# A change to a kernel

A Trainium2 kernel in raw Bass. Each change is traced through the code before it is run; then its result is given, and at the end why.

## The inputs

From the reference program:

~~~python
kernel_name = 'mk_decoder_preln_d1_seqx_r8_0a0855'
~~~

The reference program's inputs, by name, type and shape:

~~~text
x: float32 [16, 64, 256]
ctx_2048: float32 [16, 64, 256]
L0_attn_norm_w: float32 [256]
L0_attn_input_proj_w: float32 [512, 256]
L0_attn_conv_w: float32 [512, 1, 4]
L0_attn_conv_b: float32 [512]
L0_attn_x_proj_w: float32 [1024, 512]
L0_attn_dt_proj_w: float32 [512, 512]
L0_attn_A_log: float32 [512]
L0_attn_out_proj_w: float32 [256, 512]
L0_xattn_Wq: float32 [64, 64]
L0_xattn_bq: float32 [64]
L0_xattn_Wk: float32 [64, 64]
L0_xattn_bk: float32 [64]
L0_xattn_Wv: float32 [64, 64]
L0_xattn_bv: float32 [64]
L0_xattn_Wo: float32 [64, 64]
L0_xattn_bo: float32 [64]
L0_ffn_w_gating: float32 [2, 256, 1024]
L0_ffn_w_linear: float32 [1024, 256]
~~~

## The kernel

This version passes the check below. Parts that the changes do not touch are left out, as marked.

~~~python
from contextlib import ExitStack
import numpy as np
import concourse.bass as bass
from concourse import mybir
P = 128
TOK, D = 1024, 256
T = 64
INNER = 512
CT = INNER // P
NT = TOK // P
HALVES = 2
HT = NT // HALVES
HN = TOK // HALVES
# ... lines 14 to 22 left out
EPS = 1e-5
MAGIC = 1.5 * 2.0 ** 23
FLT_MIN = 2.0 ** -126
DT_LO = float(np.log(np.expm1(0.001)))
DT_HI = float(np.log(np.expm1(1.0)))
DECAY_LO = float(np.exp(-10.0))
TANH_HI = float(np.tanh(5.0))
F32 = mybir.dt.float32
BF16 = mybir.dt.bfloat16
F16 = mybir.dt.float16
FP8 = mybir.dt.float8e4
ALU = mybir.AluOpType
ACT = mybir.ActivationFunctionType
AX = mybir.AxisListType.X
CW, CB, CA = 0, 4, 5
WV, WO = range(2)
# ... lines 39 to 44 stand in the diff
    ctx_v = ctx.rearrange("(t p) d -> p t d", p=P)
    out_v = out.rearrange("(t p) d -> p t d", p=P)
    with ExitStack() as es:
        def sb(name, shape, dt=F32):
            return es.enter_context(nc.sbuf_tensor(name, shape, dt))
        def sem(name):
            return es.enter_context(nc.semaphore(name))
        ps = es.enter_context(nc.psum_tensor("ps", [P, 8, 512], F32))
        X = sb("X", [P, NT, D])
        R = sb("R", [P, NT, D])
        identf = sb("identf", [P, P])
        identb = sb("identb", [P, P], BF16)
        identh = sb("identh", [P, P], F16)
        ones = sb("ones", [P, P])
        chn = sb("chn", [P, CT, 6])
        normw = sb("normw", [P, D])
        W32 = sb("W32", [P, W_END])
        W3 = sb("W3", [P, W_END], BF16)
# ... lines 63 to 72 left out
        asum = sb("asum", [P, 4])
        ws = sb("ws", [P, 4])
        rws = sb("rws", [P, 4])
        ws127 = sb("ws127", [P, 4])
        alog = sb("alog", [P, 4, CT])
        negA = sb("negA", [P, CT])
        bst = sb("bst", [P, NT, 6])
        mv = sb("mv", [P, NT, 2])
        vv = sb("vv", [P, HALVES, 2, HT])
        nhalf = sb("nhalf", [P, 2 * HT])
        rr = sb("rr", [P, HALVES, 2, HT])
        ra = sb("ra", [P, HALVES, 2, HT])
        xmw = sb("xmw", [P, HT, D])
        xqt = sb("xqt", [P, HT, D], BF16)
        am = sb("am", [P, HALVES, 3, HT])
        rc = sb("rc", [P, 2, HALVES, HT])
# ... lines 89 to 94 stand in the diff
        xpp = sb("xpp", [P, HALVES, CT, HB, TC])
        xc = sb("xc", [P, HALVES, CT, HN])
        xq = sb("xq", [P, HALVES, CT, HN], BF16)
        dtt = sb("dtt", [P, CT, HN])
        da = sb("da", [P, CT, HN])
        al = sb("al", [P, CT, HB, TS])
        bb = sb("bb", [P, CT, HN])
        uu = sb("uu", [P, CT, HB, TS])
        cc = sb("cc", [P, CT, HN])
        pp = sb("pp", [P, CT, HB, TS])
        hh = sb("hh", [P, CT, HB, TS])
        e0 = sb("e0", [P, HB, TS], BF16)
        stk = [xpp[:, h].rearrange("p c b t -> p (c b t)").bitcast(F16) for h in range(HALVES)]
        part = lambda h, n: stk[h][:, n * 2 * HG * D:(n + 1) * 2 * HG * D].rearrange(
            "p (b h t) -> p b h t", b=2, h=HG)
        zt = [pp[:, i].rearrange("p b t -> p (b t)")[:, 0:HN] for i in range(HT)]
# ... lines 111 to 122 left out
        vst = [dtt[:, 2 * i:2 * i + 2].rearrange("p b (k h d) -> p b k h d", k=2, h=HEADS) for i in range(2)]
# ... lines 124 to 134 left out
        frs = sb("frs", [P, NT])
        x3n = [bb[:, 1, i * D:(i + 1) * D] for i in range(2)]
        x3T = [bb[:, 2 + i, 0:KD * P // 4].bitcast(FP8).rearrange("p (k n) -> p k n", k=KD) for i in range(2)]
        gl = [uu[:, 3 * i].rearrange("p b t -> p (b t)")[:, 0:NHID * P // 2].bitcast(BF16).rearrange("p (h t) -> p h t", h=NHID)
              for i in range(2)]
        a8 = [uu[:, 1 + i].rearrange("p b t -> p (b t)")[:, 0:NHID * P // 4].bitcast(FP8).rearrange("p (h t) -> p h t", h=NHID)
              for i in range(2)]
        ob = bb[:, 2, P:2 * P].bitcast(BF16)
        in_x = [sem(f"in_x{h}") for h in range(HALVES)]
        in_small = sem("in_small")
        in_w = [sem(f"in_w{i}") for i in range(4)]
        in_att = sem("in_att")
        out_done = sem("out_done")
        consts = sem("consts")
        identb_ok = sem("identb_ok")
        w_abs = sem("w_abs")
# ... lines 151 to 157 stand in the diff
        dvc = sem("dvc")
        acc = sem("acc")
        plc = sem("plc")
        var_ok = sem("var_ok")
        rstd_ok = sem("rstd_ok")
        res_sc = sem("res_sc")
        res_ok = sem("res_ok")
        xq_tok = sem("xq_tok")
        am_ok = sem("am_ok")
        qt_full = sem("qt_full")
        qt_evac = sem("qt_evac")
        bc_full = sem("bc_full")
        bc_evac = sem("bc_evac")
        xo_full = sem("xo_full")
        xo_read = sem("xo_read")
        taps_ok = sem("taps_ok")
        cv_full = sem("cv_full")
        tap_ok = sem("tap_ok")
        conv_tap = sem("conv_tap")
        conv_ok = sem("conv_ok")
        xt_full = sem("xt_full")
        mx_ok = sem("mx_ok")
        xf_ok = sem("xf_ok")
        xb_full = sem("xb_full")
# ... lines 182 to 192 stand in the diff
        dec_ok = sem("dec_ok")
        al_ok = sem("al_ok")
        uT_full = sem("uT_full")
        uu_ok = sem("uu_ok")
        c_full = sem("c_full")
        th_ok = sem("th_ok")
        ccl_ok = sem("ccl_ok")
        scan_ok = sem("scan_ok")
        hm_ok = sem("hm_ok")
        hT_full = sem("hT_full")
        y_ok = sem("y_ok")
        tz_ok = sem("tz_ok")
        z_ok = sem("z_ok")
        zm_ok = sem("zm_ok")
        mz_ok = sem("mz_ok")
        zf_ok = sem("zf_ok")
# ... lines 209 to 246 left out
        def w3(first, kt, n, cols):
            return W3[:, first + kt * n + cols.start:first + kt * n + cols.stop]
        @blk.sync
        def _(sp):
            sp.dma_start(X[:, 0:HT, :], x_v[:, 0:HT, :]).then_inc(in_x[0], 16)
            sp.dma_start(normw[:], norm_w).then_inc(in_small, 16)
            sp.dma_start(identf[:], ident).then_inc(in_small, 16)
            sp.dma_start(chn[:], chan).then_inc(in_small, 16)
            sp.dma_start(W32[:, W_IN:W_DT].rearrange("p (k n) -> p k n", k=KD),
                         w_in.rearrange("(k p) n -> p k n", p=P)).then_inc(in_w[0], 16)
            sp.dma_start(X[:, HT:NT, :], x_v[:, HT:NT, :]).then_inc(in_x[1], 16)
            for i, (w, k) in enumerate([(w_dt, CT), (w_x, CT), (w_out, CT)]):
                a, b = WSPAN[i + 1]
                sp.dma_start(W32[:, a:b].rearrange("p (k n) -> p k n", k=k),
# ... lines 261 to 265 left out
            sp.wait_ge(w_tern, 4)
            sp.dma_start(W32[:, 0:4096].rearrange("p (g k n) -> p g k n", g=2, k=KD),
                         w_gate.rearrange("g (k p) n -> p g k n", p=P)).then_inc(in_f[0], 16)
            sp.dma_start(W32[:, 4096:6144].rearrange("p (k n) -> p k n", k=NHID),
# ... lines 270 to 273 left out
            for stack in kst:
                sp.dma_start(stack[3::32], zo[0:GRP, 1:2, :].to_broadcast([GRP, 2, 512]).rearrange(
                    "p b (h t) -> p b h t", h=HG)).then_inc(kone, 16)
            def keys(i, c, b):
# ... lines 278 to 283 left out
                for part, low in enumerate((0, 1, 0)):
                    sp.dma_start(kst[slot][part::4, b], qkp[slot][64 + 32 * b:96 + 32 * b, low]).then_inc(k_in[slot][b], 16)
            def queries(i, c, b):
# ... lines 287 to 289 left out
                for part, low in enumerate((0, 0, 1)):
# ... lines 291 to 346 left out
        def _(pool):
            pool.memset(ones[:], 1.0).then_inc(consts, 1)
            pool.memset(magic[:], MAGIC).then_inc(consts, 1)
            pool.memset(nhalf[:], -0.5).then_inc(consts, 1)
            pool.memset(xpp[:], 0.0).then_inc(consts, 1)
            pool.memset(nmagic[:], -MAGIC).then_inc(consts, 1)
            pool.wait_ge(consts, 3)
            def norm_powers(h):
# ... lines 355 to 358 left out
                pool.tensor_scalar(ra[:, h, 0, :], rr[:, h, 0, :], 1.0, 0.0, ALU.mult, ALU.add).then_inc(plc, 1)
                pool.wait_ge(plc, 3 * h + 1)
                pool.tensor_scalar(ra[:, h, 0, :], ra[:, h, 0, :], 1.0, 1.0, ALU.mult, ALU.add).then_inc(plc, 1)
                pool.tensor_tensor(ra[:, h, 1, :], mv[:, h * HT:(h + 1) * HT, 0], rr[:, h, 0, :],
                                   ALU.mult).then_inc(plc, 1)
                pool.wait_ge(plc, 3 * h + 3)
                pool.tensor_scalar(ra[:, h, 1, :], ra[:, h, 1, :], -1.0, 0.0, ALU.mult, ALU.add).then_inc(res_sc, 1)
            norm_powers(0)
            pool.wait_ge(in_small, 48)
            for ct in range(CT):
                for k in range(4):
                    pool.tensor_scalar(taps[:, ct, k], identf[:], chn[:, ct, CW + k:CW + k + 1], 0.0, ALU.mult,
                                       ALU.add).then_inc(taps_ok, 1)
            pool.memset(al[:], 0.0).then_inc(consts, 1)
            pool.memset(uu[:], 0.0).then_inc(consts, 1)
            pool.memset(e0[:, :, 1:TS], 0.0).then_inc(consts, 1)
            pool.memset(e0[:, :, 0:1], 1.0).then_inc(consts, 1)
            pool.wait_ge(consts, 9)
            norm_powers(1)
# ... lines 378 to 386 stand in the diff
            pool.wait_ge(cv_full, DVE_CT + CT)
            pool.memset(zo[:, 0], 0.0).then_inc(zo_ok, 1)
            pool.memset(zo[:, 1], 1.0).then_inc(zo_ok, 1)
            for stack in (*qst, *kst):
                pool.memset(stack, 0.0).then_inc(zo_ok, 1)
            power(0)
            def rotate(qk, i, c):
                j, slot = 2 * i + c, c % 2
                pool.wait_ge(qk_read[qk], j + 1)
                if not (isinstance(j, int) and j < 1):
                    pool.wait_ge(qk_lo[qk], j)
                    pool.wait_ge(qk_hi[qk], j)
                pool.tensor_tensor(rot[qk], tqk[qk][:, 0], tqk[qk][:, 1], ALU.add).then_inc(qk_add[qk], 1)
                pool.wait_ge(qk_add[qk], 2 * j + 1)
                pool.tensor_tensor(rot[qk], rot[qk], bct[:, qk], ALU.add).then_inc(qk_add[qk], 1)
# ... lines 402 to 419 left out
            pool.wait_ge(z_ok, CT * HALVES)
# ... lines 421 to 442 left out
            pool.tensor_copy(w8g[:].rearrange("p g k n -> p (g k n)"), W32[:, 0:4096], saturate=False).then_inc(f8_ok, 1)
            pool.wait_ge(in_f[1], 16)
            pool.tensor_copy(w8l[:].rearrange("p k n -> p (k n)"), W32[:, 4096:6144], saturate=False).then_inc(f8_ok, 1)
            for n, (a, b) in enumerate(FSPAN):
# ... lines 447 to 449 left out
        def _(act):
            acn = [0]
            def link(ins):
                acn[0] += 1
                ins.then_inc(acc, 1)
                act.wait_ge(acc, acn[0])
            def absum(i):
                a, b = WSPAN[i]
                act.wait_ge(in_w[i], 16)
                act.activation(W3[:, a:b], W32[:, a:b], ACT.Abs, accum_out=asum[:, i:i + 1]).then_inc(w_abs, 1)
            def round_w(i):
                a, b = WSPAN[i]
                act.wait_ge(w_scale, i + 1)
                act.activation(W32[:, a:b], W32[:, a:b], ACT.Identity, bias=magic[:, 0:1],
                               scale=rws[:, i:i + 1]).then_inc(w_rounded[i], 1)
            def tokens(h):
# ... lines 466 to 468 left out
                act.activation(xqT[:], ps[:, 0, :].bitcast(BF16).rearrange("p (k n) -> p k n", k=KD),
                               ACT.Copy).then_inc(qt_evac, 1)
# ... lines 471 to 473 left out
                act.activation(scb[:], ps[:, 1, :], ACT.Copy, scale=ws127[:, 0:1]).then_inc(bc_evac, 1)
            def residual(h):
                act.wait_ge(res_sc, h + 1)
                for t in range(h * HT, (h + 1) * HT):
                    act.activation(R[:, t], X[:, t], ACT.Identity, bias=ra[:, h, 1, t % HT:t % HT + 1],
                                   scale=ra[:, h, 0, t % HT:t % HT + 1]).then_inc(res_ok, 1)
            def first_taps():
                for ct in range(DVE_CT, CT):
                    act.wait_ge(xo_read, ct + 1)
                    act.activation(xc[:, 0, ct].rearrange("p (b t) -> p b t", t=T), xpp[:, 0, ct, :, 0:T], ACT.Identity,
                                   bias=chn[:, ct, CB:CB + 1], scale=chn[:, ct, CW:CW + 1]).then_inc(tap_ok, 1)
            def convolved(h, cts):
                for ct in cts:
                    act.wait_ge(cv_full, DVE_CT * h + ct + 1)
                    act.activation(xc[:, h, ct], ps[:, CONV[h] + ct % 2, :], ACT.Identity,
                                   bias=chn[:, ct, CB:CB + 1]).then_inc(conv_ok, 1)
            def rounded_x(h, i):
                act.wait_ge(mx_ok, h + 1)
                act.activation(xc[:, h, i], ps[:, 4 + i, :], ACT.Identity, bias=magic[:, 0:1],
                               scale=rc[:, 0, h, i:i + 1]).then_inc(xf_ok, 1)
            def integers(dst, bank, full, i, done):
                act.wait_ge(*full)
                act.activation(dst[:, :, i * P:(i + 1) * P], ps[:, bank, :].rearrange("p (c t) -> p c t", c=CT),
# ... lines 497 to 516 stand in the diff
                    act.wait_ge(hm_ok, CT * h)
                act.activation(al[:, ct, :, 1:TS], ps[:, 4 + ct, :].rearrange("p (b t) -> p b t", t=T), ACT.Exp,
                               scale=negA[:, ct:ct + 1]).then_inc(dec_ok, 1)
            def scan_input(h, ct):
                act.wait_ge(uT_full, CT * h + ct + 1)
                if h:
                    act.wait_ge(hm_ok, CT * h)
                act.activation(uu[:, ct, :, 1:TS], ps[:, 4 + ct, :].rearrange("p (b t) -> p b t", t=T),
                               ACT.Copy).then_inc(uu_ok, 1)
            def tanh_c(h, i):
                act.wait_ge(c_full, CT * h + i + 1)
                if h:
                    act.wait_ge(z_ok, CT * h)
                act.activation(cc[:, i], ps[:, 4 + i, :], ACT.Tanh, scale=sxw[:, h, 1, i:i + 1]).then_inc(th_ok, 1)
            def tanh_y(h, i):
                act.wait_ge(y_ok, CT * h + i + 1)
                act.activation(zt[i], cc[:, i], ACT.Tanh, scale=0.5).then_inc(tz_ok, 1)
            def rounded_z(h, i):
                act.wait_ge(mz_ok, h + 1)
                act.activation(zt[i], zt[i], ACT.Identity, bias=magic[:, 0:1],
                               scale=rc[:, 1, h, i:i + 1]).then_inc(zf_ok, 1)
# ... lines 538 to 545 left out
                rounded_x(h, 3)
            def quantise_z(h):
                rounded_z(h, 0)
                rounded_z(h, 1)
                turned_z(h, 0)
                rounded_z(h, 2)
                turned_z(h, 1)
                rounded_z(h, 3)
                turned_z(h, 2)
                turned_z(h, 3)
            def scan_inputs(h):
                decay(h, 0)
                decay(h, 1)
                scan_input(h, 0)
                decay(h, 2)
                scan_input(h, 1)
# ... lines 562 to 569 stand in the diff
            first_taps()
            absum(2)
# ... lines 572 to 602 stand in the diff
            act.preload_act_table(ACT.Exp)
            convolved(1, (0, 1))
            for i in range(HT):
                tanh_c(0, i)
            residual(0)
            convolved(1, (2, 3))
            for i in range(HT):
# ... lines 610 to 627 stand in the diff
                tanh_c(1, i)
            for i in range(HT):
                tanh_y(1, i)
            quantise_z(1)
            def high(qk, i, c):
                j, slot = 2 * i + c, c % 2
                act.wait_ge(qk_add[qk], 2 * j + 2)
                if not (isinstance(j, int) and j < 2):
                    k = i + c // 2
                    for b in range(2):
                        act.wait_ge(st_in[slot][b], 16 * 4 * k)
                        act.wait_ge(k_in[slot][b], 16 * 3 * k)
                act.activation(qkp[slot][:, 0, qk], rot[qk], ACT.Copy).then_inc(qk_hi[qk], 1)
            def values(i, c):
                j, slot = 2 * i + c, c % 2
                act.wait_ge(v_full, j + 1)
# ... lines 644 to 648 left out
                for b in range(2):
                    last = act.activation(vst[slot][:, b, :, :, 0:HD], v[:, 0:2, b], ACT.Copy)
                last.then_inc(v_read, 1)
            def maxima(i, c, b):
# ... lines 653 to 656 left out
                act.activation(mT[b], ps[0:GRP, 7, 0:D].bitcast(F16), ACT.Copy).then_inc(mt_read, 1)
            def exps(j, u, q):
# ... lines 659 to 661 left out
                act.activation(pt[2 * (u % 2) + q], ps[:, 2 + 2 * q:4 + 2 * q, :], ACT.Exp).then_inc(e_ok, 1)
            def weighted(j, b):
# ... lines 664 to 666 left out
                act.activation(oS[b], ps[:, 6, :], ACT.Copy).then_inc(o_read, 1)
            def back(j):
# ... lines 669 to 671 left out
                act.activation(attT, ps[:, 7, 0:D], ACT.Copy).then_inc(at_read, 1)
# ... lines 673 to 710 left out
            def turn_x3(j, c):
                act.activation(x3T[c % 2], ps[:, 0, 0:D].rearrange("p (k n) -> p k n", k=KD), ACT.Copy,
# ... lines 713 to 728 left out
            def output(j):
# ... lines 730 to 732 left out
                act.activation(ob, ps[:, 5, 0:D], ACT.Copy).then_inc(y_read, 1)
# ... lines 734 to 745 left out
        def _(dve):
            chain = [0]
            def link(ins):
                chain[0] += 1
                ins.then_inc(dvc, 1)
                dve.wait_ge(dvc, chain[0])
            def norm(h):
# ... lines 753 to 756 left out
                link(last)
                for t in range(h * HT, (h + 1) * HT):
                    last = dve.bn_aggr(mv[:, t], bst[:, t])
                link(last)
                dve.tensor_scalar(vv[:, h, 0], mv[:, tiles, 1], EPS, None, ALU.add)
                dve.tensor_scalar(vv[:, h, 1], mv[:, tiles, 1], 1.0 + EPS, EPS * EPS, ALU.mult,
                                  ALU.add).then_inc(var_ok, 1)
            def centre_tokens(h):
                if h == 0:
                    dve.wait_ge(in_small, 48)
                for i in range(HT):
                    last = dve.scalar_tensor_tensor(xmw[:, i], X[:, h * HT + i], mv[:, h * HT + i, 0:1], normw[:],
                                                    ALU.subtract, ALU.mult)
                link(last)
            def largest_token(h):
                link(dve.tensor_reduce(am[:, h, 0], xmw[:], AX, ALU.max, apply_absolute_value=True))
                dve.wait_ge(rstd_ok, h + 1)
                link(dve.tensor_tensor(am[:, h, 0], am[:, h, 0], rr[:, h, 1], ALU.mult))
                dve.tensor_scalar(am[:, h, 0], am[:, h, 0], EPS, None, ALU.max).then_inc(am_ok, 1)
                dve.wait_ge(am_ok, h + 1)
                link(dve.reciprocal(qs[:, h, 0], am[:, h, 0]))
                link(dve.scalar_tensor_tensor(qs[:, h, 1], qs[:, h, 0], 127.0, rr[:, h, 1], ALU.mult, ALU.mult))
            def round_tokens(h):
                for i in range(HT):
                    last = dve.tensor_scalar(xmw[:, i], xmw[:, i], qs[:, h, 1, i:i + 1], MAGIC, ALU.mult, ALU.add)
                link(last)
                if h:
                    dve.wait_ge(qt_full, h)
                dve.tensor_scalar(xqt[:], xmw[:], MAGIC, None, ALU.subtract).then_inc(xq_tok, 1)
            def scale_w(i):
                count = (W_DT - W_IN, W_X - W_DT, W_OUT - W_X, W_END - W_OUT)[i] * P
                dve.wait_ge(w_sum, i + 1)
                bank = 7 if i < 2 else 2
                link(dve.tensor_scalar(ws[:, i:i + 1], ps[:, bank, 64 * i:64 * i + 1], 1.0 / count, EPS, ALU.mult, ALU.add))
                dve.tensor_scalar(ws127[:, i:i + 1], ws[:, i:i + 1], 1.0 / 127.0, None, ALU.mult)
# ... lines 792 to 798 stand in the diff
                else:
                    dve.tensor_scalar(W3[:, a:b], W3[:, a:b], 1.0, -1.0, ALU.min, ALU.max).then_inc(w_tern, 1)
            def scaled_input(h):
                dve.wait_ge(bc_evac, h + 1)
                for ct in range(CT):
                    dve.wait_ge(xo_full, CT * h + ct + 1)
                    dve.tensor_tensor(xpp[:, h, ct, :, 2:2 + T], ps[:, 2 + ct % 2, :].rearrange("p (b t) -> p b t", t=T),
                                      scb[:].rearrange("p (b t) -> p b t", t=T), ALU.mult).then_inc(xo_read, 1)
            def convolve():
                for k in (1, 2, 3):
                    for ct in range(DVE_CT, CT):
                        if k == 1:
                            dve.wait_ge(tap_ok, ct - DVE_CT + 1)
                        else:
                            dve.wait_ge(conv_tap, (k - 2) * (CT - DVE_CT) + ct - DVE_CT + 1)
# ... lines 814 to 819 stand in the diff
                    last = dve.tensor_reduce(am[:, h, 1, i:i + 1], ps[:, 4 + i, :], AX, ALU.max,
                                             apply_absolute_value=True)
                link(last)
                link(dve.tensor_scalar(am[:, h, 1], am[:, h, 1], EPS, None, ALU.max))
# ... lines 824 to 846 stand in the diff
            def scans(h, cts=range(CT)):
                flat = lambda a: a[:, ct].rearrange("p b t -> p (b t)")
                if h:
                    dve.wait_ge(zq_ok, CT * h)
                for ct in cts:
                    dve.wait_ge(dec_ok, CT * h + ct + 1)
                    dve.tensor_scalar(al[:, ct, :, 1:TS], al[:, ct, :, 1:TS], DECAY_LO, None, ALU.max).then_inc(al_ok, 1)
                    dve.wait_ge(al_ok, CT * h + ct + 1)
                    dve.tensor_tensor_scan(flat(pp), flat(al), e0[:].rearrange("p b t -> p (b t)"), 0.0, ALU.mult,
                                           ALU.add).then_inc(scan_ok, 1)
                    dve.wait_ge(uu_ok, CT * h + ct + 1)
                    dve.tensor_tensor_scan(flat(hh), flat(uu), flat(al), 0.0, ALU.add, ALU.mult).then_inc(scan_ok, 1)
                    dve.wait_ge(scan_ok, 2 * (CT * h + ct + 1))
                    dve.scalar_tensor_tensor(da[:, ct].rearrange("p (b t) -> p b t", t=T), pp[:, ct, :, 1:TS], FLT_MIN,
                                             hh[:, ct, :, 1:TS], ALU.is_ge, ALU.mult).then_inc(hm_ok, 1)
            def gate(h, i):
                dve.wait_ge(hT_full, CT * h + i + 1)
                dve.wait_ge(ccl_ok, CT * h + i + 1)
                dve.tensor_tensor(cc[:, i], ps[:, 4 + i, :], cc[:, i], ALU.mult).then_inc(y_ok, 1)
            def silu(h, i):
                dve.wait_ge(tz_ok, CT * h + i + 1)
                dve.scalar_tensor_tensor(zt[i], zt[i], 1.0, cc[:, i], ALU.add, ALU.mult).then_inc(z_ok, 1)
# ... lines 869 to 871 left out
            def largest_z(h):
# ... lines 873 to 878 left out
                link(dve.tensor_scalar(am[:, h, 2], am[:, h, 2], 0.5, EPS, ALU.mult, ALU.max))
                link(dve.reciprocal(rc[:, 1, h], am[:, h, 2]))
                dve.tensor_scalar(sco[:, h], am[:, h, 2], ws127[:, 3:4], None, ALU.mult)
                dve.tensor_scalar(rc[:, 1, h], rc[:, 1, h], 63.5, None, ALU.mult).then_inc(mz_ok, 1)
            def add_output(h, tiles=range(HT)):
                dve.wait_ge(mz_ok, h + 1)
                dve.wait_ge(res_ok, HT * (h + 1))
                for i in tiles:
                    dve.wait_ge(xo_full, CT * (HALVES + h) + i + 1)
                    t = h * HT + i
                    dve.scalar_tensor_tensor(R[:, t], ps[:, 2 + i % 2, 0:D], sco[:, h, i:i + 1], R[:, t], ALU.mult,
                                             ALU.add).then_inc(xo_read, 1)
# ... lines 891 to 893 left out
            def moments(j):
                dve.bn_aggr(nmv[:], nst[:]).then_inc(n_ag, 1)
                dve.wait_ge(n_ag, j + 1)
                dve.tensor_scalar(nve[:], nmv[:, 1:2], EPS, None, ALU.add).then_inc(n_ve, 1)
            def normalise(j):
# ... lines 899 to 902 left out
                dve.tensor_scalar(x1n, tile, nmv[:, 0:1], nrs[0][:], ALU.subtract, ALU.mult).then_inc(x1n_ok, 1)
            def cossin(qk, j):
# ... lines 905 to 908 left out
                dve.tensor_tensor(tqk[qk], ps[:, bank, :].rearrange("p (a t) -> p a t", a=2), ropet[:],
                                  ALU.mult).then_inc(qk_read[qk], 1)
            norm(0)
            centre_tokens(0)
            largest_token(0)
            round_tokens(0)
            dve.tensor_copy(identb[:], identf[:])
            dve.tensor_copy(identh[:], identf[:]).then_inc(identb_ok, 1)
            scale_w(0)
            ternary(0)
            dve.wait_ge(consts, 4)
            scaled_input(0)
            scale_w(1)
            convolve()
            norm(1)
# ... lines 924 to 929 stand in the diff
            link(dve.scalar_tensor_tensor(alog[:, 3, :], chn[:, :, CA], 0.0, alog[:, 2, :], ALU.max, ALU.add))
# ... lines 931 to 939 stand in the diff
                dve.tensor_scalar(xmw[:, qk], ropet[:, 0], attb[:, 2 * qk:2 * qk + 1], None,
                                  ALU.mult).then_inc(bias_ok, 1)
                dve.wait_ge(bias_ok, 2 * qk + 1)
# ... lines 943 to 949 stand in the diff
            scans(0, (2, 3))
            for i in range(HT):
                clip_c(0, i)
# ... lines 953 to 960 stand in the diff
            dve.wait_ge(n_st, 1)
            moments(0)
            scan_inputs(1)
            add_output(0, (2, 3))
            normalise(0)
            scans(1, (0,))
            scans(1, (1,))
            cossin(1, 0)
            dve.wait_ge(xo_read, CT * (HALVES + 1))
            stats(1)
            dve.wait_ge(n_st, 2)
            scans(1, (2,))
            moments(1)
            cossin(0, 0)
            scans(1, (3,))
# ... lines 976 to 996 left out
            def divide(j, b):
# ... lines 998 to 1003 left out
                dve.tensor_tensor(att[:, :, 64 * b:64 * b + 64].rearrange("p q (h d) -> p q h d", h=HEADS),
                                  w[:, :, :, 0:HD],
                                  rec[:].rearrange("p (q h a) -> p q h a", q=2, a=1).to_broadcast([P, 2, HEADS, HD]),
                                  ALU.mult).then_inc(nm_read, 1)
            def residual(j):
                tile = R[:, bass.ds(j, 1), :].rearrange("p a d -> p (a d)")
                dve.wait_ge(wo_full, j + 1)
                dve.scalar_tensor_tensor(tile, ps[:, 7, 0:D], bo2[:], tile, ALU.add, ALU.add).then_inc(x2_ok, 1)
# ... lines 1012 to 1016 left out
            dve.wait_ge(xo_read, CT * 2 * HALVES)
            dve.wait_ge(bo_full, 1)
            dve.tensor_scalar(bo2[:], ps[:, 7, 0:1], attb[:, BO:BO + 1], None, ALU.add).then_inc(x2_ok, 1)
            def variances(a, b):
# ... lines 1021 to 1027 left out
                dve.tensor_scalar(fve[:, a:b], fmv[:, a:b, 1], EPS, None, ALU.add).then_inc(f_ve, 1)
# ... lines 1029 to 1071 left out
            def normalise3(j, c):
                if not (isinstance(j, int) and j < 2):
                    dve.wait_ge(x3_full, j - 1)
                dve.tensor_scalar(x3n[c % 2], token(j), fmv[:, bass.ds(j, 1), 0], frs[:, bass.ds(j, 1)], ALU.subtract,
                                  ALU.mult).then_inc(x3n_ok, 1)
            def add(j):
                dve.wait_ge(y_read, j + 1)
                dve.tensor_tensor(token(j), ob, token(j), ALU.add).then_inc(y_done, 1)
            def feed(i, c, last=9):
# ... lines 1081 to 1093 left out
                dve.tensor_tensor(a8[c % 2], ps[:, up:up + 2, :].rearrange("p a (h t) -> p (a h) t", t=P), gl[c % 2],
                                  ALU.mult, saturate=False).then_inc(up_read, 1)
                if not first:
                    add(j - 1)
# ... lines 1098 to 1112 left out
            add(NT - 1)
        @blk.tensor
        def _(pe):
            def weight_sum(i):
                pe.wait_ge(w_abs, i + 1)
                if i:
                    pe.wait_ge(w_scale, i)
                bank = 7 if i < 2 else 2
                pe.matmul(ps[:, bank, 64 * i:64 * i + 1], ones[:], asum[:, i:i + 1], start=True,
                          stop=True).then_inc(w_sum, 1)
            def broadcast(bank, src, full):
                for i in range(HT):
                    last = pe.matmul(ps[:, bank, i * P:(i + 1) * P], src[:, i:i + 1].to_broadcast([P, P]), identf[:],
# ... lines 1126 to 1143 left out
                    if h:
                        pe.wait_ge(y_ok, CT * (h - 1) + i + 1)
                    tile_major(ps[:, 4 + i, :], xc[:, h], i, xt_full)
            def back_x(h, i):
                pe.wait_ge(xf_ok, CT * h + i + 1)
                for ct in range(CT):
                    last = pe.transpose(ps[:, 4 + i, ct * P:(ct + 1) * P], xc[:, h, i, ct * P:(ct + 1) * P], identf[:])
                last.then_inc(xb_full, 1)
            def project(h, i, first, n, c0, full):
                for k in range(CT):
                    last = pe.matmul(ps[:, 4 + i, :], xq[:, h, k, i * P:(i + 1) * P], w3(first, k, n, slice(c0, c0 + INNER)),
                                     start=k == 0, stop=k == CT - 1)
                last.then_inc(full, 1)
            def project_dt(h, i):
                pe.wait_ge(xq_ok, CT * h + i + 1)
                project(h, i, W_DT, INNER, 0, dt_full)
# ... lines 1160 to 1176 stand in the diff
                for ct in range(CT):
                    pe.wait_ge(dec_ok, CT * h + ct + 1)
                    channel_major(ct, bb, uT_full)
            def project_c(h, i):
                pe.wait_ge(uu_ok, CT * h + i + 1)
                project(h, i, W_X, 2 * INNER, INNER, c_full)
            def tokens_h(h):
                pe.wait_ge(hm_ok, CT * (h + 1))
                for i in range(HT):
                    pe.wait_ge(th_ok, CT * h + i + 1)
                    tile_major(ps[:, 4 + i, :], da, i, hT_full)
            def back_z(h, i):
                pe.wait_ge(zf_ok, CT * h + i + 1)
                if h == 0 and i < 2:
                    pe.wait_ge((qt_evac, bc_evac)[i], HALVES)
                elif h == 0:
# ... lines 1193 to 1208 left out
            def project_in(h, cts=range(CT)):
                pe.wait_ge(w_tern, 1)
                pe.wait_ge(qt_evac, h + 1)
                for ct in cts:
                    if CT * h + ct >= 2:
                        pe.wait_ge(xo_read, CT * h + ct - 1)
                    for k in range(KD):
                        last = pe.matmul(ps[:, 2 + ct % 2, :], w3(W_IN, k, INNER, slice(ct * P, ct * P + P)),
                                         xqT[:, k, :], start=k == 0, stop=k == KD - 1)
                    last.then_inc(xo_full, 1)
# ... lines 1219 to 1230 left out
            def project_out(h, tiles=range(HT)):
                pe.wait_ge(w_tern, 4)
                for i in tiles:
                    pe.wait_ge(zq_ok, CT * h + i + 1)
                    if h == 0 and i < 2:
                        pe.wait_ge(conv_ok, CT * HALVES)
                    else:
                        pe.wait_ge(xo_read, CT * (HALVES + h) + i - 1)
# ... lines 1239 to 1242 left out
            bank7 = [(zq_ok, CT * HALVES)]
            def take(reader, value):
                pe.wait_ge(*bank7[0])
                bank7[0] = (reader, value)
            def project_qk(qk, i, c):
# ... lines 1248 to 1257 left out
                pe.wait_ge(ctxt_in[slot], 16 * (i + c // 2 + 1))
                for r in range(2):
                    for k, src in enumerate((x1n, ctxt[slot])):
                        last = pe.matmul(ps[64 * k:64 * k + 64, bank, r * D:(r + 1) * D], attqk[:, k, qk, r], src,
                                         start=True, stop=True)
                last.then_inc(qk_full[qk], 1)
            pe.wait_ge(consts, 1)
            weight_sum(0)
            transpose_tokens(0)
            project_in(0)
            weight_sum(1)
            convolve(0, range(DVE_CT))
            pe.wait_ge(w_scale, 2)
            pe.wait_ge(xo_read, CT)
            weight_sum(2)
            tokens_x(0)
# ... lines 1274 to 1290 stand in the diff
            convolve(1, (2, 3))
            tokens_h(0)
            tokens_x(1)
            steps(1)
# ... lines 1295 to 1302 stand in the diff
            for i in range(HT):
                project_c(1, i)
            pe.wait_ge(in_att, 64)
            for qk in (1, 0):
                project_qk(qk, 0, 0)
            tokens_h(1)
            project_qk(1, 0, 1)
            project_qk(0, 0, 1)
            for i in range(HT):
                back_z(1, i)
            project_out(1)
            def values(i, c):
                j, slot = 2 * i + c, c % 2
                take(v_read, j + 1)
                pe.wait_ge(ctxv_in, 16 * (j + 1))
# ... lines 1318 to 1504 left out
def rope_tables():
# ... lines 1506 to 1509 left out
    c = np.ones((HD, D), np.float32)
# ... lines 1511 to 1560 left out
~~~

## The check

Each version is built for the chip and then run in the instruction-level simulator with its race detector on. The run must end, and the outputs must be finite and agree with the reference within bounds. A version can fail by a data race, a semaphore race, a deadlock, NaN or inf, wrong values, a read of memory that it has not written, or a refusal by the build. The simulator fills memory that was never written with NaN and refuses most reads of bytes that still belong to an earlier tile.

## Change 1, to the kernel above

~~~diff
--- before.py
+++ after.py
@@ -39,6 +39,7 @@
 BV, BO = 4, 5
 W_IN, W_DT, W_X, W_OUT = 0, 1024, 3072, 7168
 W_END = 8192
+WCH = 512
 WSPAN = [(W_IN, W_DT), (W_DT, W_X), (W_X, W_OUT), (W_OUT, W_END)]
 def decoder(nc, x, ctx, w_in, w_dt, w_x, w_out, chan, norm_w, att_qk, att_w, att_b, rope, ident, w_gate, w_lin, out):
     x_v = x.rearrange("(t p) d -> p t d", p=P)
@@ -89,6 +90,8 @@
         qs = sb("qs", [P, HALVES, 2, HT])
         sco = sb("sco", [P, HALVES, HT])
         sxw = sb("sxw", [P, HALVES, 2, HT])
+        lim1 = sb("lim1", [P, 4])
+        lim = sb("lim", [P, HALVES, 4, HT])
         xqT = sb("xqT", [P, KD, HN], BF16)
         scb = sb("scb", [P, HN])
         taps = sb("taps", [P, CT, 4, P])
@@ -151,7 +154,7 @@
         w_sum = sem("w_sum")
         w_scale = sem("w_scale")
         w_rounded = [sem(f"w_rounded{i}") for i in range(4)]
-        plw = sem("plw")
+        plw = [None, None, sem("plw2"), sem("plw3")]
         w_tern = sem("w_tern")
         a_ok = sem("a_ok")
         na_ok = sem("na_ok")
@@ -182,11 +185,9 @@
         xq_ok = sem("xq_ok")
         dt_full = sem("dt_full")
         exp_ok = sem("exp_ok")
-        dt_read = sem("dt_read")
         dcl_ok = sem("dcl_ok")
         dt_ok = sem("dt_ok")
         b_full = sem("b_full")
-        b_read = sem("b_read")
         bcl_ok = sem("bcl_ok")
         u_ok = sem("u_ok")
         dtT_full = sem("dtT_full")
@@ -378,9 +379,16 @@
             for i in (2, 3):
                 a, b = WSPAN[i]
                 pool.wait_ge(w_scale, i + 1)
-                pool.tensor_scalar(W32[:, a:b], W32[:, a:b], rws[:, i:i + 1], MAGIC, ALU.mult, ALU.add).then_inc(plw, 1)
-                pool.wait_ge(plw, i - 1)
-                pool.tensor_scalar(W3[:, a:b], W32[:, a:b], 1.0, -MAGIC, ALU.mult, ALU.add).then_inc(w_rounded[i], 1)
+                for n, k in enumerate(range(a, b, WCH)):
+                    pool.tensor_scalar(W32[:, k:k + WCH], W32[:, k:k + WCH], rws[:, i:i + 1], MAGIC, ALU.mult,
+                                       ALU.add).then_inc(plw[i], 1)
+                    if k > a:
+                        pool.wait_ge(plw[i], n)
+                        pool.tensor_scalar(W3[:, k - WCH:k], W32[:, k - WCH:k], 1.0, -MAGIC, ALU.mult,
+                                           ALU.add).then_inc(w_rounded[i], 1)
+                pool.wait_ge(plw[i], n + 1)
+                pool.tensor_scalar(W3[:, b - WCH:b], W32[:, b - WCH:b], 1.0, -MAGIC, ALU.mult,
+                                   ALU.add).then_inc(w_rounded[i], 1)
             def power(j):
                 pool.wait_ge(n_ve, j + 1)
                 pool.tensor_tensor(nrs[0][:], nve[:], nhalf[:, 0:1], ALU.pow).then_inc(n_rs, 1)
@@ -497,20 +505,12 @@
                                ACT.Identity, bias=nmagic[:, 0:1]).then_inc(done, 1)
             def turned_x(h, i):
                 integers(xq[:, h], 4 + i, (xb_full, CT * h + i + 1), i, xq_ok)
-            def read_dt(h, i):
-                act.wait_ge(dt_full, CT * h + i + 1)
-                if h:
-                    act.wait_ge(u_ok, CT * h)
-                act.activation(dtt[:, i], ps[:, 4 + i, :], ACT.Copy, scale=sxw[:, h, 0, i:i + 1]).then_inc(dt_read, 1)
             def exp_dt(h, i):
                 act.wait_ge(dcl_ok, CT * h + i + 1)
-                act.activation(dtt[:, i], dtt[:, i], ACT.Exp).then_inc(exp_ok, 1)
+                act.activation(dtt[:, i], dtt[:, i], ACT.Exp, scale=sxw[:, h, 0, i:i + 1]).then_inc(exp_ok, 1)
             def ln_dt(h, i):
                 act.wait_ge(exp_ok, CT * h + i + 1)
                 act.activation(dtt[:, i], dtt[:, i], ACT.Ln, bias=ones[:, 0:1]).then_inc(dt_ok, 1)
-            def read_b(h, i):
-                act.wait_ge(b_full, CT * h + i + 1)
-                act.activation(bb[:, i], ps[:, 4 + i, :], ACT.Copy, scale=sxw[:, h, 1, i:i + 1]).then_inc(b_read, 1)
             def decay(h, ct):
                 act.wait_ge(dtT_full, CT * h + ct + 1)
                 if h:
@@ -562,8 +562,13 @@
                 decay(h, 3)
                 scan_input(h, 2)
                 scan_input(h, 3)
+            act.preload_act_table_set("natural_log_exp_and_others")
+            act.wait_ge(consts, 2)
+            act.wait_ge(in_small, 48)
+            link(act.activation(alog[:, 0, :], chn[:, :, CA], ACT.Abs))
+            link(act.activation(alog[:, 1, :], alog[:, 0, :], ACT.Exp, scale=-1.0))
+            act.activation(alog[:, 2, :], alog[:, 1, :], ACT.Ln, bias=ones[:, 0:1]).then_inc(a_ok, 1)
             absum(0)
-            act.wait_ge(consts, 2)
             round_w(0)
             tokens(0)
             absum(1)
@@ -572,31 +577,15 @@
             round_w(1)
             convolved(0, range(DVE_CT))
             absum(3)
-            act.preload_act_table_set("natural_log_exp_and_others")
-            act.wait_ge(in_small, 48)
-            link(act.activation(alog[:, 0, :], chn[:, :, CA], ACT.Abs))
-            link(act.activation(alog[:, 1, :], alog[:, 0, :], ACT.Exp, scale=-1.0))
-            act.activation(alog[:, 2, :], alog[:, 1, :], ACT.Ln, bias=ones[:, 0:1]).then_inc(a_ok, 1)
             act.wait_ge(consts, 9)
             quantise_x(0)
-            read_dt(0, 0)
             turned_x(0, 2)
-            read_dt(0, 1)
             turned_x(0, 3)
-            read_dt(0, 2)
-            exp_dt(0, 0)
-            exp_dt(0, 1)
-            read_dt(0, 3)
             tokens(1)
-            read_b(0, 0)
-            exp_dt(0, 2)
-            ln_dt(0, 0)
-            read_b(0, 1)
-            exp_dt(0, 3)
-            ln_dt(0, 1)
-            read_b(0, 2)
-            ln_dt(0, 2)
-            read_b(0, 3)
+            for i in range(HT):
+                exp_dt(0, i)
+                if i:
+                    ln_dt(0, i - 1)
             ln_dt(0, 3)
             act.wait_ge(na_ok, 1)
             scan_inputs(0)
@@ -610,18 +599,15 @@
                 tanh_y(0, i)
             residual(1)
             quantise_x(1)
-            read_dt(1, 0)
             turned_x(1, 2)
-            read_dt(1, 1)
             turned_x(1, 3)
-            read_dt(1, 2)
-            read_dt(1, 3)
             quantise_z(0)
             act.preload_act_table_set("natural_log_exp_and_others")
             for i in range(HT):
                 exp_dt(1, i)
-                read_b(1, i)
-                ln_dt(1, i)
+                if i:
+                    ln_dt(1, i - 1)
+            ln_dt(1, 3)
             scan_inputs(1)
             act.preload_act_table(ACT.Exp)
             for i in range(HT):
@@ -792,7 +778,7 @@
                 dve.reciprocal(rws[:, i:i + 1], ws[:, i:i + 1]).then_inc(w_scale, 1)
             def ternary(i):
                 a, b = WSPAN[i]
-                dve.wait_ge(w_rounded[i], 1)
+                dve.wait_ge(w_rounded[i], 1 if i < 2 else (WSPAN[i][1] - WSPAN[i][0]) // WCH)
                 if i < 2:
                     link(dve.tensor_scalar(W3[:, a:b], W32[:, a:b], MAGIC, 1.0, ALU.subtract, ALU.min))
                     dve.tensor_scalar(W3[:, a:b], W3[:, a:b], -1.0, None, ALU.max).then_inc(w_tern, 1)
@@ -814,6 +800,11 @@
                         v = xc[:, 0, ct].rearrange("p (b t) -> p b t", t=T)
                         dve.scalar_tensor_tensor(v, xpp[:, 0, ct, :, k:k + T], chn[:, ct, CW + k:CW + k + 1], v,
                                                  ALU.mult, ALU.add).then_inc(conv_ok if k == 3 else conv_tap, 1)
+            def limits():
+                dve.wait_ge(w_scale, 3)
+                for k, (w, value) in enumerate(((1, DT_HI), (1, DT_LO), (2, 5.0), (2, -5.0))):
+                    last = dve.tensor_scalar(lim1[:, k:k + 1], rws[:, w:w + 1], value, None, ALU.mult)
+                link(last)
             def largest_x(h):
                 for i in range(HT):
                     dve.wait_ge(xt_full, CT * h + i + 1)
@@ -824,23 +815,36 @@
                 link(dve.reciprocal(rc[:, 0, h], am[:, h, 1]))
                 for k in range(2):
                     dve.tensor_scalar(sxw[:, h, k], am[:, h, 1], ws127[:, 1 + k:2 + k], None, ALU.mult)
-                dve.tensor_scalar(rc[:, 0, h], rc[:, 0, h], 127.0, None, ALU.mult).then_inc(mx_ok, 1)
+                link(dve.tensor_scalar(rc[:, 0, h], rc[:, 0, h], 127.0, None, ALU.mult))
+                dve.tensor_tensor(lim[:, h], rc[:, 0, h].rearrange("p (a i) -> p a i", a=1).to_broadcast([P, 4, HT]),
+                                  lim1[:].rearrange("p (k a) -> p k a", a=1).to_broadcast([P, 4, HT]),
+                                  ALU.mult).then_inc(mx_ok, 1)
             def clip_dt(h, i):
-                dve.wait_ge(dt_read, CT * h + i + 1)
-                dve.tensor_scalar(dtt[:, i], dtt[:, i], DT_HI, DT_LO, ALU.min, ALU.max).then_inc(dcl_ok, 1)
+                dve.wait_ge(dt_full, CT * h + i + 1)
+                if h:
+                    dve.wait_ge(dtT_full, CT * h)
+                dve.tensor_scalar(dtt[:, i], ps[:, 4 + i, :], lim[:, h, 0, i:i + 1], lim[:, h, 1, i:i + 1], ALU.min,
+                                  ALU.max).then_inc(dcl_ok, 1)
             def clip_b(h, i):
-                dve.wait_ge(b_read, CT * h + i + 1)
-                dve.tensor_scalar(bb[:, i], bb[:, i], 5.0, -5.0, ALU.min, ALU.max).then_inc(bcl_ok, 1)
+                dve.wait_ge(b_full, CT * h + i + 1)
+                if h:
+                    dve.wait_ge(uT_full, CT * h)
+                dve.tensor_scalar(bb[:, i], ps[:, 4 + i, :], lim[:, h, 2, i:i + 1], lim[:, h, 3, i:i + 1], ALU.min,
+                                  ALU.max).then_inc(bcl_ok, 1)
             def times_dt(h, i):
                 dve.wait_ge(bcl_ok, CT * h + i + 1)
                 dve.wait_ge(dt_ok, CT * h + i + 1)
-                dve.tensor_tensor(bb[:, i], bb[:, i], dtt[:, i], ALU.mult).then_inc(u_ok, 1)
+                dve.scalar_tensor_tensor(bb[:, i], bb[:, i], sxw[:, h, 1, i:i + 1], dtt[:, i], ALU.mult,
+                                         ALU.mult).then_inc(u_ok, 1)
+            def clips(h):
+                clip_dt(h, 0)
+                for i in range(HT):
+                    if i + 1 < HT:
+                        clip_dt(h, i + 1)
+                    clip_b(h, i)
             def scan_inputs(h):
-                clip_b(h, 0)
-                for i in range(1, HT):
-                    clip_b(h, i)
-                    times_dt(h, i - 1)
-                times_dt(h, HT - 1)
+                for i in range(HT):
+                    times_dt(h, i)
             def clip_c(h, i):
                 dve.wait_ge(th_ok, CT * h + i + 1)
                 dve.tensor_scalar(cc[:, i], cc[:, i], TANH_HI, -TANH_HI, ALU.min, ALU.max).then_inc(ccl_ok, 1)
@@ -924,6 +928,7 @@
             centre_tokens(1)
             ternary(1)
             scale_w(2)
+            limits()
             largest_x(0)
             scale_w(3)
             dve.wait_ge(a_ok, 1)
@@ -931,9 +936,14 @@
             dve.tensor_scalar(negA[:], alog[:, 3, :], -1.0, None, ALU.mult).then_inc(na_ok, 1)
             largest_token(1)
             round_tokens(1)
+            clip_dt(0, 0)
+            clip_dt(0, 1)
+            clip_dt(0, 2)
             ternary(2)
+            clip_dt(0, 3)
             for i in range(HT):
-                clip_dt(0, i)
+                clip_b(0, i)
+            scaled_input(1)
             dve.wait_ge(xq_tok, HALVES)
             dve.wait_ge(in_att, 64)
             for qk in range(2):
@@ -943,7 +953,6 @@
                 dve.scalar_tensor_tensor(bct[:, qk], ropet[:, 1], attb[:, 2 * qk + 1:2 * qk + 2], xmw[:, qk],
                                          ALU.mult, ALU.add).then_inc(bias_ok, 1)
             scan_inputs(0)
-            scaled_input(1)
             dve.wait_ge(consts, 9)
             scans(0, (0, 1))
             ternary(3)
@@ -953,8 +962,7 @@
                 gate(0, i)
             largest_x(1)
             largest_z(0)
-            for i in range(HT):
-                clip_dt(1, i)
+            clips(1)
             add_output(0, (0, 1))
             dve.wait_ge(xo_read, CT * HALVES + 1)
             stats(0)
@@ -1160,17 +1168,28 @@
             def steps(h):
                 back_x(h, 0)
                 back_x(h, 1)
-                for i in range(HT):
-                    if i + 2 < HT:
-                        back_x(h, i + 2)
-                    project_dt(h, i)
+                project_dt(h, 0)
+                back_x(h, 2)
+                project_dt(h, 1)
+                back_x(h, 3)
+                project_dt(h, 2)
+                if h:
+                    project_b(h, 0)
+                    project_b(h, 1)
+                project_dt(h, 3)
+                if h == 0:
+                    pe.wait_ge(w_tern, 3)
+                    project_b(h, 0)
+                    project_b(h, 1)
+                project_b(h, 2)
+                project_b(h, 3)
             def project_b(h, i):
-                pe.wait_ge(dt_read, CT * h + i + 1)
+                pe.wait_ge(dcl_ok, CT * h + i + 1)
                 project(h, i, W_X, 2 * INNER, 0, b_full)
             def channels_dt(h):
                 pe.wait_ge(dt_ok, CT * (h + 1))
                 for ct in range(CT):
-                    pe.wait_ge(b_read, CT * h + ct + 1)
+                    pe.wait_ge(bcl_ok, CT * h + ct + 1)
                     channel_major(ct, dtt, dtT_full)
             def channels_u(h):
                 pe.wait_ge(u_ok, CT * (h + 1))
@@ -1274,17 +1293,11 @@
             weight_sum(3)
             pe.wait_ge(w_tern, 2)
             steps(0)
-            pe.wait_ge(w_tern, 3)
-            project_b(0, 0)
-            project_b(0, 1)
+            pe.wait_ge(w_scale, 4)
             transpose_tokens(1)
-            project_b(0, 2)
-            project_b(0, 3)
-            pe.wait_ge(w_scale, 4)
-            project_in(1, (0, 1))
+            project_in(1)
             channels_dt(0)
             channels_u(0)
-            project_in(1, (2, 3))
             convolve(1, (0, 1))
             for i in range(HT):
                 project_c(0, i)
@@ -1295,8 +1308,6 @@
             for i in range(HT):
                 back_z(0, i)
             project_out(0, (0, 1))
-            for i in range(HT):
-                project_b(1, i)
             project_out(0, (2, 3))
             channels_dt(1)
             channels_u(1)
~~~

### Trace

1. Hunks in order.
 - `WCH = 512` added.
 - SBUF `lim1` [P,4] and `lim` [P,2,4,HT] added: 16 + 128 bytes per partition.
 - `plw` becomes one semaphore each for i = 2, 3. `dt_read` and `b_read` are removed.
 - Pool rounds W_X and W_OUT in 512-column chunks.
 - ACT loses `read_dt` and `read_b`; `exp_dt` gains a scale. The `alog` block moves to the front, and the exp/ln order changes.
 - DVE `ternary` waits for 8 or 2. `limits()` is added and `largest_x` writes `lim`.
 - `clip_dt` and `clip_b` read PSUM banks 4..7. `times_dt` applies `sxw`. `clips(1)` is added, and `scaled_input(1)` moves earlier.
 - PE `steps` now includes `project_b`. `channels_dt` waits on `bcl_ok`. `transpose_tokens(1)` moves later, and `project_in(1)` is undivided.

2. Pool chunks, i=2: a=3072, b=7168, so k = 3072, 3584, ..., 6656 and n = 0..7. At n=0 only the W32 rounding is issued. At n=1 `pool.wait_ge(plw[i], n)` needs 1, which is chunk 0 complete, and W3[3072:3584] follows. At n=4 it needs 4, so chunk 3 is complete. At n=7 chunk 6 is written. The tail waits for 8 and writes W3[6656:7168]. `w_rounded[2]` gets 7 + 1 = 8, and `ternary(2)` waits 4096//512 = 8. For i=3 there are two chunks, 1 + 1 increments, and a wait of 2. The counts agree, and separate `plw` semaphores keep the two loops apart.

3. Early ACT block. It reads `ones` (first Pool memset) and `chn`. `act.wait_ge(consts, 2)` and `act.wait_ge(in_small, 48)` precede it. 48 is all three small DMAs, the full 16 each that the Trainium skill ("DMA: Bandwidth & Descriptors") requires. `link` waits sit between Abs, Exp and Ln. "ScalarE: Activation LUTs" names one set with both exp and ln and says cheap functions appear in every set, so Identity, Copy and Abs afterwards need no other set. `absum(0)` and `round_w(0)` still come after `consts` 2, so `magic` is ready.

4. Limit arithmetic. The old value was ps·sxw, with sxw = am·ws/127. In raw units a bound v becomes v·(127/am)·(1/ws). `rc` is 127/am, `rws` is 1/ws, and `lim1` is v·rws, so `lim` is the product. Indices: k=0 DT_HI and 1 DT_LO use w=1, which is w_dt; k=2, 3 (±5) use w=2, which is w_x. `sxw` 0 and 1 use `ws127` 1 and 2, matching. Shapes: rc as [P,1,4] and lim1 as [P,4,1], both broadcast to [P,4,4], equal to `lim[:, h]`. `am` is at least EPS and `ws` includes EPS, so no infinity arises. `exp_dt` scales by `sxw[:, h, 0]`; `times_dt` scales by `sxw[:, h, 1]`. Only fp32 rounding differs.

5. Do same-engine DVE reads see those small writes? "VectorE: DVE Perf Modes" warns that a fresh [P,1] scalar is read stale without a semaphore. `limits()` waits `w_scale` 3 before reading `rws`, and `link(last)` follows `lim1`. `rc` is linked before `lim` reads it, and that link comes after both `sxw` writes. `lim` itself increments `mx_ok`; `clip_dt` has no direct wait on it. The chain is `dt_full` ← `xq_ok` ← `xb_full` ← `xf_ok` ← `mx_ok`, so `dve.wait_ge(dt_full, ...)` proves `lim` landed. ACT's read of `sxw` follows `dcl_ok`, later still.

6. Operand legality. `clip_dt` has one PSUM tensor input, two SBUF fp32 [P,1] scalars and an SBUF output. The same holds for `clip_b`. `times_dt` reads only SBUF, all from partition 0. No Pool instruction gains a PSUM operand.

7. PSUM banks in half 0. `project_dt(0,i)` fills bank 4+i after `xq_ok`, when ACT has read it. DVE `clip_dt` reads it and raises `dcl_ok`. `project_b(0,i)` waits `dcl_ok` i+1 before overwriting. `clip_b` reads it and raises `bcl_ok`. `channels_dt` waits `bcl_ok` ct+1 before writing bank 4+ct. Every old `dt_read` or `b_read` guard has a successor that covers the new reader. Bank 2: `pe.wait_ge(w_scale, 4)` still stands before `project_in(1)`, so the `weight_sum(3)` result has been read.

8. Can half 0 lock? PE runs dt0, back_x2, dt1, back_x3, dt2, dt3, then waits `w_tern` 3. ACT `turned_x(0,2)` and `turned_x(0,3)` need only the back_x already issued. DVE clips 0..2, then `ternary(2)`. Pool needs `w_scale` 3 for that, given before `largest_x(0)`, and `norm_powers(1)`, served by the earlier `norm(1)`. So `w_tern` reaches 3 with no help from PE. `clip_dt(0,3)` and the four b steps follow.
 ACT sits in `tokens(1)` until PE reaches `transpose_tokens(1)`. PE gets there using only DVE clips, and DVE has already done `round_tokens(1)`. DVE `scaled_input(1)` then waits `bc_evac` 2 from that ACT step. `project_in(1)` at ct=0..3 needs `xo_read` 3, 4, 5, 6, the last two supplied by `scaled_input(1)`, now placed before any wait on `dt_ok`. ACT proceeds to exp/ln: exp0, exp1, ln0, exp2, ln1, exp3, ln2, ln3, each `exp_ok` wait being already issued. `channels_dt(0)` gets `dt_ok` 4. No cycle.

9. Can half 1 lock? PE order: dt0, dt1, dt2, b0, b1, dt3, b2, b3, with back_x 2 and 3 before dt2. DVE `clips(1)`: cdt0, cdt1, cb0, cdt2, cb1, cdt3, cb2, cb3. cdt0 and cdt1 need `dt_full` 5 and 6. b0 needs `dcl_ok` 5; cb0 needs `b_full` 5. cdt2 needs `dt_full` 7, already issued. cb1 needs b1, which needs `dcl_ok` 6. cdt3 needs dt3, right after b1. b2 and b3 need `dcl_ok` 7 and 8, from cdt2 and cdt3. DVE reaches this after `largest_z(0)`, whose `mz_ok` serves `quantise_z(0)`; ACT completes all four `turned_x` first. PE then reaches `back_z(0)`, so ACT goes on to exp. Every edge points backwards.

10. Reuse of `dtt` and `bb` in half 1. The old `u_ok` wait on ACT is gone. Now `dve.wait_ge(dtT_full, CT * h)` holds until PE has read all of half 0's `dtt`, itself after `dt_ok`. `times_dt(0)`'s read is earlier on the same DVE, and `clip_dt(1)`'s `dt_full` wait covers it, since PE passes `channels_u(0)`'s wait for `u_ok` 4 before `project_dt(1, 0)`. `clip_b(1)` waits `uT_full` 4, so PE has read `bb`.

11. Moved `scaled_input(1)`: it writes `xpp[:, 1]`, untouched by half 0's DVE convolution. `convolve(1, ...)` still follows `project_in(1)` on PE; its own waits are left out and unchanged. The banks of `back_z(0)`, `convolve` and `transpose_tokens`, and the alias lines for attention buffers, are left out too, and no printed line contradicts them.

12. Forecast: no fault found. The riskiest access is DVE's clip reading banks 4..7 and `lim` directly; it is closed by the `dt_full` chain before the read and `dcl_ok` before `project_b`. What remains uncertain is hidden waits affected by the new queue order. The version should pass.

Verdict before the run: it passes the check (chance of passing: 86 in 100).

### Result

The version passed the check.

## Why change 1 passed

A near version failed with a data race:

~~~text
RaceCondition: Single-core race (core 0)
READ(rws) without proper synchronization with prior op WRITE(rws) which is DVE instruction #63, but this READ is only synchronized with DVE instructions through #61.
Prior Instruction I-1454 : DVE Reciprocal out=[dt.float32@rws_set+2:[[4, 128], [1, 1]]] in=[dt.float32@ws_set+2:[[4, 128], [1, 1]]]  update:S[w_scale]++1
[cut]
~~~

From that version to this one:

~~~diff
--- before.py
+++ after.py
@@ -802,4 +802,5 @@
                                                  ALU.mult, ALU.add).then_inc(conv_ok if k == 3 else conv_tap, 1)
             def limits():
+                dve.wait_ge(w_scale, 3)
                 for k, (w, value) in enumerate(((1, DT_HI), (1, DT_LO), (2, 5.0), (2, -5.0))):
                     last = dve.tensor_scalar(lim1[:, k:k + 1], rws[:, w:w + 1], value, None, ALU.mult)
~~~

The easiest place to break is `limits()`. It runs directly after `scale_w(2)`, whose last instruction is `dve.reciprocal(rws[:, i:i + 1], ws[:, i:i + 1]).then_inc(w_scale, 1)`. For k = 2 and 3 it reads `rws[:, 2:3]`, just written on the same engine. `dve.wait_ge(w_scale, 3)` orders those reads after the third reciprocal.

The near version differs only by that wait. Its message names the reciprocal into `rws_set+2`, DVE #63, and a read synchronised only through #61. The reader is not named; likely it is the k = 2 `tensor_scalar`.

The deciding rule comes from the message: queue order on DVE does not synchronise a read with an earlier write. "VectorE: DVE Perf Modes" in the Trainium skill agrees that the pipeline flush is no same-engine fence. It also reports that one intervening DVE op removed the measured stale reads. Two ops (k = 0, 1) precede the k = 2 read, so wrong data on a chip is unproven and not run.

The other new reads are also ordered. `link(last)` covers `lim1`. `rc` is linked before `lim`. `lim` reaches the clips through `mx_ok`, `xf_ok`, `xb_full`, `xq_ok` and `dt_full`. Banks 4 to 7 are protected by `dcl_ok` before `project_b` and `bcl_ok` before `channels_dt`.

The trace in hindsight. Step 5 decided it: it names the `w_scale` wait, `link(last)` and the `mx_ok` chain.

Step 8 is false twice. "w_tern reaches 3 with no help from PE": `ternary(2)` follows `clip_dt(0, 0)` to `clip_dt(0, 2)`, which need `dt_full` 3 from PE; PE work after that wait is unneeded. "PE gets there using only DVE clips": it also needs `w_tern` 3, `w_scale` 4 and ACT's `xq_ok`. Neither makes a cycle.

Step 3 has one false word: `absum(0)` does not "still" come after `consts` 2. Before the change it stood in front of `act.wait_ge(consts, 2)`; only `round_w(0)` came after it. The new order is harmless, because that wait needs only Pool's first memsets.

Step 11 rested on left-out bank guards and alias lines. The pass settles, for the simulator only, the doubt about hidden waits under the new queue order.

To carry over. When a change adds a DVE instruction that reads a small tensor the previous DVE block has just written, look for a wait or an explicit drain between them that covers the write: a wait on the writer's own increment, or on that of a later DVE compute instruction (not of a trailing nop), as `link(last)` does for `lim1`. Do the same for each value the new instructions pass on to one another; a chain through other engines serves too, as it does for `lim`.
